# A change to a kernel

A Trainium2 kernel in raw Bass. Each change is traced through the code before it is run; then its result is given, and at the end why.

## The inputs

From the reference program:

~~~python
kernel_name = 'mk_recurrent_d2_jaxref_r8_6fe09d'
~~~

The reference program's inputs, by name, type and shape:

~~~text
L0_attn_x: float32 [2, 512, 256]
L0_attn_norm_scale: float32 [256]
L0_attn_in_proj_w: float32 [256, 1284]
L0_attn_conv_weight: float32 [4, 512]
L0_attn_conv_bias: float32 [512]
L0_attn_A_log: float32 [4]
L0_attn_dt_bias: float32 [4]
L0_attn_D: float32 [512]
L0_attn_out_proj_w: float32 [512, 256]
L0_ffn_gate_w: float32 [8, 256]
L0_ffn_fc1_w: float32 [8, 704, 256]
L0_ffn_fc2_w: float32 [8, 704, 256]
L0_ffn_proj_w: float32 [8, 256, 704]
L1_attn_Wq: float32 [2048, 256]
L1_attn_Wk: float32 [512, 256]
L1_attn_Wv: float32 [512, 256]
L1_attn_Wo: float32 [256, 2048]
L1_ffn_gamma: float32 [256]
L1_ffn_beta: float32 [256]
L1_ffn_weight: float32 [256, 256]
L1_ffn_bias: float32 [256]
L1_ffn_alpha: float32 [256]
~~~

## The kernel

This version passes the check below. Parts that the changes do not touch are left out, as marked.

~~~python
import concourse.bass as bass
from concourse import mybir
from contextlib import ExitStack
F32 = mybir.dt.float32
F32R = mybir.dt.float32r
BF16 = mybir.dt.bfloat16
U32 = mybir.dt.uint32
P = 128
BATCH, SEQ, C = 2, 512, 256
T = BATCH * SEQ
NT = T // P
TB = SEQ // P
KC = C // P
HALF = SEQ
DI, NH = 512, 4
NCH = DI // P
PROJ = 2 * DI + NH + 2 * P
DT0 = 2 * DI
B0, C0 = DT0 + NH, DT0 + NH + P
TAPS = 4
E, I = 8, 704
FULL = I // P
TAIL = I - FULL * P
NTAIL = E * TAIL // P
WM = 3 * C
FC2, PJ = C, 2 * C
H, KVH, HD = 32, 8, 64
GQ = H // KVH
GW = GQ * HD + 2 * HD
NR = GQ + 1
PAIRS = BATCH * GQ // 2
NCOL = P * TB * (TB + 1) // 2
PARAMS = {}
# ... lines 34 to 38 left out
NPARAM = _at
NCONST = 3 * P + E
NCOMB = E + NTAIL
MASKED = -1e30
PROJS = [("ssm", m) for m in range(NCH)] + [("B", 0), ("C", 0)] + [("gate", m) for m in range(NCH)]
POFF = [P * j * (j + 1) // 2 for j in range(TB)]
SCORES = [[(0, 3, 0)], [(0, 2, 0), (0, 0, 3 * P)], [(0, 1, 0), (1, 1, 2 * P)], [(1, 3, 0)], [(1, 2, 0), (1, 0, 3 * P)]]
MASKS = [(3 * P, 3 * P), (2 * P, 2 * P), (P, 0), (3 * P, 3 * P), (2 * P, 2 * P)]
HEADS_AT = (3, 5)
TURNED = [[(0, 0, 0)], [(0, 1, 0), (0, 3, 3 * P)], [(1, 0, 0)], [(1, 1, 0), (1, 3, 3 * P)], [(0, 2, 0), (1, 2, 2 * P)]]
STEPS = 5 * PAIRS
LAG = 6
TO_V = 2
def schedule(last, this, prep_last, prep):
    ready = [(0, 1, "VQ", 0, 0)]
    for t in range(NT):
        n = 2 * t + STEPS - 2 * NT + 1
        ready += [(n, 8, "Q", t, 0), (n + 2, 8.2, "R", t, 0), (n + 5, 6.5, "X", t, 0), (n + 6, 6.5, "X", t, 1)]
    own = [(13, 0, "VO", 0, 0)]
    for r in range(PAIRS):
        for k in range(5):
            n = 5 * r + k
            own += [(n, 2, "S", r, k), (n, 4, "E", r, k), (n + LAG, 3, "T", r, k), (n + LAG + TO_V, 5, "A", r, k)]
        for h in range(2):
            own += [(5 * r + HEADS_AT[h], 5, "N", r, h)]
        own += [(5 * r + 4 + LAG + TO_V + 1, 1, "O", r, 0)]
    for b in range(BATCH):
        for m in range(KC):
            own += [(5 * (2 * b + 1) + 4 + LAG + TO_V + 3 + 2 * m, 8.5, "W", b * KC + m, 0)]
    picked = [(n - late * STEPS, p, late, op, i, k)
              for at, late, wanted in ((own, True, last), (ready, True, prep_last), (own, False, this), (ready, False, prep))
              for n, p, op, i, k in at if wanted and (n >= STEPS) == late]
    return [z[2:] for z in sorted(picked, key=lambda z: z[:2])]
PREP = []
for _late, _op, _i, _k in schedule(False, False, False, True):
    PREP += [(_op, _i, _k)] + ([("F", _i, 0)] if _op == "Q" and _i < 6 else [])
TAKEN_EARLY = sum(z[0] == "X" for z in PREP)
LATE_W = sum(z[1] == "W" for z in schedule(True, False, False, False))
def layered_kernel(nc, x, params, consts, select, rope, w_in, w_out, w_moe, w_moe_tail, w_qkv, w_o, w_sign, out):
    ALU = mybir.AluOpType
    ACT = mybir.ActivationFunctionType
    AX = mybir.AxisListType
    ctx = ExitStack()
    with ctx:
        def sem(name):
            return ctx.enter_context(nc.semaphore(name))
        def sb(name, shape, dt=F32, scope=ctx):
            return scope.enter_context(nc.sbuf_tensor(name, shape, dt))
        bank = [ctx.enter_context(nc.psum_tensor(f"bank{i}", [P, HALF], F32)) for i in range(8)]
        cst = sb("cst", [P, NCONST])
        ident, upto, after = cst[:, 0:P], cst[:, P:2 * P], cst[:, 2 * P:3 * P]
# ... lines 90 to 100 left out
        def col(name, i=0):
            return par[:, PARAMS[name][0] + i:PARAMS[name][0] + i + 1]
        def cols(name):
            return par[:, PARAMS[name][0]:PARAMS[name][0] + PARAMS[name][1]]
# ... lines 105 to 130 left out
        BT = sb("BT", [P, T], F32, s1)
        CT = sb("CT", [P, T], F32, s1)
# ... lines 133 to 168 left out
        s3 = ExitStack()
        prob = sb("prob", [P, 2, 2, NCOL], F32, s3)
        before = prob[:, :, :, :].rearrange("p s h n -> p (s h n)")
# ... lines 172 to 189 left out
        id_r = sb("id_r", [P, P], F32R, s3)
        rot = sb("rot", [P, 2, NR, HD], F32, s3)
        qkr = sb("qkr", [P, 2, NR, HD], F32, s3)
        qk_hl = sb("qk_hl", [P, 2, NR + 1, 2, HD], F32R, s3)
        qT = sb("qT", [P, 2, GQ, T], F32R, s3)
        kT = sb("kT", [P, 2, 2, T], F32R, s3)
        v_hi = sb("v_hi", [P, 2, NT, 3 * HD], F32R, s3)
        v_lo = sb("v_lo", [P, 2, NT, 3 * HD], F32R, s3)
        nmax = sb("nmax", [P, 2, 2, TB], F32, s3)
        rsum = sb("rsum", [P, 2, 2, TB], F32, s3)
        rinv = sb("rinv", [P, 2, 2, TB], F32, s3)
        p_hi = sb("p_hi", [P, 4, HALF], F32R, s3)
        p_lo = sb("p_lo", [P, 4, HALF], F32R, s3)
        o_hi = sb("o_hi", [P, 2, 2, HALF], F32R, s3)
        o_lo = sb("o_lo", [P, 2, 2, HALF], F32R, s3)
        s3.close()
        def sems(names):
            return (sem(n) for n in names.split())
        x_in = [sem(f"x_in{b}") for b in range(BATCH)]
        par_in, cst_in, w_in_in, w_out_in, sel_in, wsg_in, rope_in, qkv_in, wo_in, out_done = sems(
# ... lines 210 to 229 left out
        wcen_ready, wsign_ready, wsT_full, wsT_ready, sign_ready, sign_full, ab_ready, g1_ready, mask_ready, vpad_ready = sems(
            "wcen_ready wsign_ready wsT_full wsT_ready sign_ready sign_full ab_ready g1_ready mask_ready vpad_ready")
        qkvhi_done, qkvlo_done, wohi_done, wolo_done, qkv_full, v_hi_done, b6_free, turned, rope_done = sems(
            "qkvhi_done qkvlo_done wohi_done wolo_done qkv_full v_hi_done b6_free turned rope_done")
        qkhi_done, qklo_done, tq_full, tq_taken = sems("qkhi_done qklo_done tq_full tq_taken")
        score_full, max_ready, exp_done, rinv_ready, prob_ready, pt_full, phi_done, plo_done, av_done = sems(
            "score_full max_ready exp_done rinv_ready prob_ready pt_full phi_done plo_done av_done")
        ohi_done, olo_done, wo_full = sems("ohi_done olo_done wo_full")
        ends = {}
        def end_phase(eng):
            k = ends[eng.engine] = ends.get(eng.engine, 0) + 1
            eng.drain().then_inc(phase_done, 1)
            eng.wait_ge(phase_done, 5 * k)
        def stepper(eng, signal):
            n = [0]
            def then(ins):
                n[0] += 1
                ins.then_inc(signal, 1)
                eng.wait_ge(signal, n[0])
            return then
        vec = nc.vector
        TT, TS, STT = vec.tensor_tensor, vec.tensor_scalar, vec.scalar_tensor_tensor
        pool = nc.gpsimd
        mm = nc.tensor.matmul
        block = ctx.enter_context(nc.Block())
        def carried(c):
            return c - c // TB
# ... lines 257 to 293 left out
        def _(dve):
            then = stepper(dve, vstep)
            def norm_stats(src, ready=None):
                for t in range(NT):
                    if ready:
                        ready(t)
                    ins = vec.bn_stats(stats[:, t, :], src[:, t, :])
                    ins.then_inc(stat_ready, 1)
                dve.wait_ge(stat_ready, NT * norms[0] + NT)
                for t in range(NT):
                    ins = vec.bn_aggr(mv[:, t, :], stats[:, t, :])
                    ins.then_inc(aggr_ready, 1)
                dve.wait_ge(aggr_ready, NT * norms[0] + NT)
                norms[0] += 1
            norms = [0]
            roots = [0]
            def rsqrt_asked(src, eps):
                TS(root_arg, src, eps, None, ALU.add).then_inc(var_ready, 1)
            def rsqrt_made(dst):
                roots[0] += 1
                dve.wait_ge(root_ready, roots[0])
                then(vec.reciprocal(dst, root))
                then(TT(sv[:, 3, :], root_arg, dst, ALU.mult))
                then(TT(sv[:, 3, :], sv[:, 3, :], dst, ALU.mult))
                then(TS(sv[:, 3, :], sv[:, 3, :], -0.5, 1.5, ALU.mult, ALU.add))
                then(TT(dst, dst, sv[:, 3, :], ALU.mult))
            def rsqrt(dst, src, eps):
                rsqrt_asked(src, eps)
                rsqrt_made(dst)
# ... lines 323 to 332 left out
            for src, scale, ready in ((h_tok, sv[:, 7, :], h_ready), (xn_tok, rstd, xn_ready)):
                for t in range(NT):
                    TS(src[:, t, :], x_tok[:, t, :], mv[:, t, 0:1], scale[:, t:t + 1], ALU.subtract, ALU.mult).then_inc(ready, 1)
            for k in range(KC * BATCH):
                b, c = k // KC, k % KC
# ... lines 338 to 381 left out
            def weigh_experts():
                dve.wait_ge(e2_ready, 1)
                then(TS(pr[:, 2, :], pr[:, 1, :], 1.0, None, ALU.add))
                then(vec.reciprocal(pr[:, 3, :], pr[:, 2, :]))
                then(TT(pr[:, 4, :], pr[:, 1, :], pr[:, 3, :], ALU.mult))
                for k in range(2):
                    then(TT(onehot[:, :, k, :], onehot[:, :, k, :],
                            pr[:, 3 + k, :].unsqueeze(2).to_broadcast([P, NT, E]), ALU.mult))
                then(TT(cmb[:, :, :], onehot[:, :, 0, :], onehot[:, :, 1, :], ALU.add))
                then(vec.tensor_copy(cmb_h[:, :, :], cmb[:, :, :]))
                then(vec.tensor_copy(cmb_hl[:, :, 0:E], cmb_h[:, :, :].bitcast(F32)))
                TT(cmb_hl[:, :, E:2 * E], cmb[:, :, :], cmb_h[:, :, :].bitcast(F32), ALU.subtract).then_inc(comb_ready, 1)
# ... lines 394 to 412 left out
            def lower_y(c):
                ts = slice(c * P, (c + 1) * P)
                dve.wait_ge(y_hi_done, c + 1)
                TT(y_lo[:, :, ts], gate[:, :, ts], y_hi[:, :, ts].bitcast(F32), ALU.subtract).then_inc(y_lo_done, 1)
            def residual(b):
                cs = slice(b * HALF, (b + 1) * HALF)
                for m in range(KC):
                    dve.wait_ge(s_full, b * KC + m + 1)
                    TT(sT[:, m, cs], bank[6 * (1 - b) + m][:, :], xnT[:, m, cs], ALU.add).then_inc(s_part, 1)
            def scan_front(c):
# ... lines 423 to 432 left out
                xt = bank[3][:, :].rearrange("p (h q) -> p h q", h=NH)
                TT(x_dt[:, c % 2, :, :], xt, dt[:, c, :].unsqueeze(2).to_broadcast([P, NH, P]), ALU.mult).then_inc(xdt_ready, 1)
                TT(x_end[:, c % 2, :, :], xt, w_end[:, c % 2, :].unsqueeze(2).to_broadcast([P, NH, P]), ALU.mult).then_inc(xend_ready, 1)
            def scan_back(c):
                ts = slice(c * P, (c + 1) * P)
# ... lines 438 to 442 left out
                if c % TB:
                    TT(state[:, :, :], state[:, :, :], added, ALU.add).then_inc(state_ready, 1)
                else:
                    vec.tensor_copy(state[:, :, :], added).then_inc(state_ready, 1)
# ... lines 447 to 466 left out
            def expert(e, chunks):
                for i in range(chunks):
                    for s in range(2):
                        u = e * (2 * FULL) + (2 * i + s)
                        dve.wait_ge(ab_full, u + 1)
                        dve.wait_ge(weighted, u + 1)
                        TT(act_h[:, s, :], act_c[:, s, :], bank[2 + s][:, :], ALU.mult).then_inc(h_made, 1)
                        dve.wait_ge(hhi_done, u + 1)
                        TT(h_lo[:, s, :], act_h[:, s, :], h_hi[:, s, :].bitcast(F32), ALU.subtract).then_inc(hlo_done, 1)
            with dve.Fori(0, E) as e:
                expert(e, FULL)
# ... lines 478 to 483 left out
            for n in range(NT // 2):
                dve.wait_ge(back_full, n + 1)
                xt2 = x_tok[:, 2 * n:2 * n + 2, :]
                TT(xt2, xt2, bank[n][:, :].rearrange("p (t c) -> p t c", c=C), ALU.add).then_inc(x_ready, 1)
            end_phase(dve)
            norm_stats(x_tok)
            rsqrt(rstd, mv[:, :, 1], 1e-5)
            for t in range(NT):
                TS(xn1[:, t, :], x_tok[:, t, :], mv[:, t, 0:1], rstd[:, t:t + 1], ALU.subtract, ALU.mult).then_inc(xn_ready, 1)
            for k in range(KC * BATCH):
                b, c = k // KC, k % KC
                cs = slice(b * HALF, (b + 1) * HALF)
                dve.wait_ge(hi_done, 2 * KC * BATCH + k + 1)
                TT(xnT_lo[:, c, cs], bank[k][:, :], xnT_hi[:, c, cs].bitcast(F32), ALU.subtract).then_inc(lo_done, 1)
            def gating(part):
                if part == 0:
                    dve.wait_ge(xn_ready, 2 * NT)
                    norm_stats(xn1)
                    rsqrt_asked(mv[:, :, 1], 1e-5)
                elif part == 1:
                    rsqrt_made(rrms)
                    for t in range(NT):
                        TS(xn2[:, t, :], xn1[:, t, :], mv[:, t, 0:1], rrms[:, t:t + 1], ALU.subtract, ALU.mult).then_inc(h_ready, 1)
                elif part == 2:
                    dve.wait_ge(wsg_in, 16)
                    then(vec.reduce_sum(wst[:, :, 0:1], wsg[:, :, :], axis=AX.X))
                    then(TS(wst[:, :, 1:2], wst[:, :, 0:1], 1.0 / C, None, ALU.mult))
                    for m in range(KC):
                        TS(wcen[:, m, :], wsg[:, m, :], wst[:, m, 1:2], None, ALU.subtract).then_inc(wcen_ready, 1)
                    TT(ab[:, :], cols("alpha"), cols("bias"), ALU.mult).then_inc(ab_ready, 1)
            def prep_v(g, a, t, qk_bank):
                tt = g * NT + t
                sl, hd2 = t % 2, HD // 2
                cosv = rp[:, t % TB, 0, :].unsqueeze(1).to_broadcast([P, NR, HD])
                sinv = rp[:, t % TB, 1, :].unsqueeze(1).to_broadcast([P, NR, HD])
                qk = qk_bank[:, 0:NR * HD].rearrange("p (h d) -> p h d", d=HD)
                dve.wait_ge(v_hi_done, tt + 1)
                if not isinstance(tt, int) or tt > 1:
                    dve.wait_ge(qklo_done, tt - 1)
                TT(qkr[:, sl, :, :], qk, cosv, ALU.mult)
                TT(rot[:, sl, :, 0:hd2], qk[:, :, hd2:HD], sinv[:, :, 0:hd2], ALU.mult)
                TT(rot[:, sl, :, hd2:HD], qk[:, :, 0:hd2], sinv[:, :, hd2:HD], ALU.mult).then_inc(turned, 1)
                TT(v_lo[:, a, t, HD:2 * HD], qk_bank[:, NR * HD:GW], v_hi[:, a, t, HD:2 * HD].bitcast(F32),
                   ALU.subtract).then_inc(b6_free, 1)
            def attend(now, now_set, steps):
                for late, op, i, k in steps:
                    g, a = (now - 1, 1 - now_set) if late else (now, now_set)
                    q = g * PAIRS + i
                    u = q * 5 + k
                    if op == "S":
                        bk = bank[(i + k) % 2]
                        dve.wait_ge(score_full, u + 1)
                        segs = SCORES[k]
                        if k == 2:
                            vec.tensor_reduce(out=nmax[:, i % 2, :, 1:2], in_=bk[:, :].rearrange("p (h n) -> p h n", h=2),
                                              op=ALU.max, axis=AX.X, negate=True).then_inc(max_ready, 1)
                        else:
                            for h, j, at in segs:
                                ins = vec.tensor_reduce(out=nmax[:, i % 2, h, j:j + 1], in_=bk[:, at:at + (j + 1) * P],
                                                        op=ALU.max, axis=AX.X, negate=True)
                            ins.then_inc(max_ready, 1)
                    elif op == "N":
                        dve.wait_ge(exp_done, q * 5 + (HEADS_AT[k] + 2))
                        vec.reciprocal(rinv[:, i % 2, k, :], rsum[:, i % 2, k, :]).then_inc(rinv_ready, 1)
                    elif op == "T":
                        b_ = (i + k) % 4
                        dve.wait_ge(phi_done, u + 1)
                        TT(p_lo[:, b_, :], bank[2 + b_ % 2][:, :], p_hi[:, b_, :].bitcast(F32), ALU.subtract).then_inc(plo_done, 1)
                    elif op == "O":
                        b, m = i // 2, i % 2
                        dve.wait_ge(ohi_done, q + 1)
                        TT(o_lo[:, b, m, :], bank[4 + m][:, :], o_hi[:, b, m, :].bitcast(F32), ALU.subtract).then_inc(olo_done, 1)
                    elif op == "W":
                        b, m = i // KC, i % KC
                        cs = slice(b * HALF, (b + 1) * HALF)
                        dve.wait_ge(wo_full, g * (BATCH * KC) + (i + 2))
                        TT(sT[:, m, cs], sT[:, m, cs], bank[6][:, :], ALU.add).then_inc(b6_free, 1)
                    elif op == "Q":
                        prep_v(g + 1, 1 - a, i, bank[6])
            dve.wait_ge(rope_in, 16)
            for op, i, k in PREP:
                if op == "Q":
                    prep_v(0, 0, i, bank[i % 3])
                elif op == "F":
                    gating(i)
            dve.wait_ge(vpad_ready, 5)
            attend(0, 0, schedule(False, True, True, True))
            with dve.Fori(0, KVH // 2 - 1) as gp:
                for a in range(2):
                    attend(gp * 2 + (1 + a), 1 - a, schedule(True, True, True, True))
            attend(KVH - 1, 1, schedule(True, True, True, False))
            attend(KVH, 0, schedule(True, False, False, False))
# ... lines 576 to 581 left out
            for n in range(NT // 2):
                dve.wait_ge(back_full, NT // 2 + n + 1)
                xt2 = x_tok[:, 2 * n:2 * n + 2, :]
                TT(xt2, xt2, bank[n][:, :].rearrange("p (t c) -> p t c", c=C), ALU.add).then_inc(x_ready, 1)
        @block.scalar
        def _(act):
            actv = nc.scalar.activation
            def root(n):
                act.wait_ge(var_ready, n + 1)
                actv(sv[:, 2, :], sv[:, 0, :], ACT.Sqrt).then_inc(root_ready, 1)
# ... lines 592 to 634 left out
            def upper_y(c):
                ts = slice(c * P, (c + 1) * P)
                act.wait_ge(y_ready, c + 1)
                actv(y_hi[:, :, ts], gate[:, :, ts], ACT.Copy).then_inc(y_hi_done, 1)
# ... lines 639 to 668 left out
            def split_hi(slot, n, arrived):
                act.wait_ge(slot_in[slot], arrived)
                act.wait_ge(hslot_free, n * 2 + 2)
                actv(w_hi[:, slot, :], wraw[:, slot, :], ACT.Copy).then_inc(whi_done, 1)
# ... lines 673 to 678 left out
            def expert(e, chunks, tail_next):
                for i in range(chunks):
                    for s in range(2):
                        u = e * (2 * FULL) + (2 * i + s)
                        act.wait_ge(ab_full, u + 1)
                        actv(act_s[:, s, :], bank[s][:, :], ACT.Silu).then_inc(silu_done, 1)
                        if s == 0 and (i + 2 < chunks or tail_next):
                            j = i + 2
                            split_hi(j % FULL, e * FULL + j, (e + (1 + j // FULL)) * 16)
                        act.wait_ge(h_made, u + 1)
                        act.wait_ge(hslot_free, u + (2 * FULL - 1))
                        actv(h_hi[:, s, :], act_h[:, s, :], ACT.Copy).then_inc(hhi_done, 1)
# ... lines 691 to 710 left out
            def gating(part):
                if part == 0:
                    root(3)
                elif part == 2:
                    for m in range(KC):
                        act.wait_ge(wcen_ready, m + 1)
                        actv(wsg[:, m, :], wcen[:, m, :], ACT.Sign).then_inc(wsign_ready, 1)
                elif part == 3:
                    for k in range(KC * BATCH):
                        b, c = k // KC, k % KC
                        act.wait_ge(tr_full, 3 * KC * BATCH + k + 1)
                        actv(signT[:, c, b * HALF:(b + 1) * HALF], bank[4 + k % 3][:, :], ACT.Sign, scale=col("gamma", c),
                             bias=col("beta", c)).then_inc(sign_ready, 1)
                elif part == 4:
                    act.wait_ge(wsT_full, 1)
                    actv(wsT[:, :, :], bank[4 + KC * BATCH % 3][:, :].rearrange("p (k o) -> p k o", k=KC), ACT.Copy).then_inc(wsT_ready, 1)
                elif part == 5:
                    act.wait_ge(ab_ready, 1)
                    for n in range(KC * BATCH):
                        m, s = n // 2, n % 2
                        act.wait_ge(sign_full, n + 1)
                        actv(g1T[:, m, s * HALF:(s + 1) * HALF], bank[4 + (KC * BATCH + 1 + n) % 3][:, :], ACT.Silu,
                             scale=col("alpha", m), bias=ab[:, m:m + 1]).then_inc(g1_ready, 1)
            def weights_q(g):
                act.wait_ge(qkv_in, g * 16 + 16)
                if not isinstance(g, int) or g:
                    act.wait_ge(qkv_full, g * NT)
                actv(qkv_hi[:, :, :], qkv_raw[:, :, :], ACT.Copy).then_inc(qkvhi_done, 1)
            def prep_copy(g, a, t, qk_bank):
                tt = g * NT + t
                act.wait_ge(qkv_full, tt + 1)
                if t == 0 and not (isinstance(g, int) and g <= 1):
                    act.wait_ge(av_done, (g - 1) * STEPS + (4 - STEPS // 2))
                if t == TB and not (isinstance(g, int) and g <= 1):
                    act.wait_ge(av_done, (g - 1) * STEPS + 4)
                actv(v_hi[:, a, t, HD:2 * HD], qk_bank[:, NR * HD:GW], ACT.Copy).then_inc(v_hi_done, 1)
            def prep_hi(g, t):
                tt = g * NT + t
                act.wait_ge(rope_done, tt + 1)
                if not isinstance(tt, int) or tt > 1:
                    act.wait_ge(tq_full, tt * 2 - 2)
                actv(qk_hl[:, t % 2, 0:NR, 0, :], qkr[:, t % 2, :, :], ACT.Copy)
                actv(qk_hl[:, t % 2, NR, 0, :], qkr[:, t % 2, GQ, :], ACT.Copy).then_inc(qkhi_done, 1)
            def prep_take(g, a, t, k, turn_bank):
                tt = g * NT + t
                act.wait_ge(tq_full, tt * 2 + (1 + k))
                dst = qT[:, a, :, t * P:(t + 1) * P] if k == 0 else kT[:, a, :, t * P:(t + 1) * P]
                n = GQ if k == 0 else 2
                actv(dst, turn_bank[:, 0:n * P].rearrange("p (h n) -> p h n", n=P), ACT.Copy,
                     scale=1.0 if k == 0 else HD ** -0.5).then_inc(tq_taken, 1)
            def attend(now, now_set, steps):
                for late, op, i, k in steps:
                    g, a = (now - 1, 1 - now_set) if late else (now, now_set)
                    q = g * PAIRS + i
                    u = q * 5 + k
                    if op == "E":
                        bk = bank[(i + k) % 2]
                        act.wait_ge(max_ready, u + 1)
                        if k == 0 and (not isinstance(g, int) or q > 1):
                            act.wait_ge(pt_full, q * 5 - 5)
                        for h, j, at in SCORES[k]:
                            ins = actv(prob[:, i % 2, h, POFF[j]:POFF[j] + (j + 1) * P], bk[:, at:at + (j + 1) * P], ACT.Exp,
                                       bias=nmax[:, i % 2, h, j:j + 1], accum_out=rsum[:, i % 2, h, j:j + 1])
                        ins.then_inc(exp_done, 1)
                    elif op == "T":
                        b_ = (i + k) % 4
                        act.wait_ge(pt_full, u + 1)
                        act.wait_ge(av_done, u + 1)
                        actv(p_hi[:, b_, :], bank[2 + b_ % 2][:, :], ACT.Copy).then_inc(phi_done, 1)
                    elif op == "O":
                        b, m = i // 2, i % 2
                        act.wait_ge(av_done, q * 5 + 9)
                        if m == 0 and not (isinstance(g, int) and b * KC + g * (BATCH * KC) <= 1):
                            act.wait_ge(wo_full, g * (BATCH * KC) + (b * KC - 1))
                        actv(o_hi[:, b, m, :], bank[4 + m][:, :], ACT.Copy).then_inc(ohi_done, 1)
                    elif op == "VO":
                        act.wait_ge(wo_in, g * 16 + 16)
                        act.wait_ge(wo_full, g * (BATCH * KC) + 1)
                        actv(wo_hi[:, :, :], wo_raw[:, :, :], ACT.Copy).then_inc(wohi_done, 1)
                    elif op == "VQ":
                        weights_q(g + 1)
                    elif op == "Q":
                        prep_copy(g + 1, 1 - a, i, bank[6])
                    elif op == "R":
                        prep_hi(g + 1, i)
                    elif op == "X":
                        prep_take(g + 1, 1 - a, i, k, bank[7])
            act.sem_inc(exp_done, 2)
            act.wait_ge(vpad_ready, 4)
            for op, i, k in PREP:
                if op == "Q":
                    prep_copy(0, 0, i, bank[i % 3])
                elif op == "R":
                    prep_hi(0, i)
                elif op == "X":
# ... lines 806 to 815 left out
        def _(gp_):
            GT = pool.tensor_tensor
            gp_.wait_ge(w_in_hi_done, 1)
            GT(w_in_lo[:, :, :], w_in_sb[:, :, :], w_in_hi[:, :, :].bitcast(F32), ALU.subtract).then_inc(w_in_ready, 1)
            gp_.wait_ge(w_out_hi_done, 1)
            GT(w_out_lo[:, :, :], w_out_sb[:, :, :], w_out_hi[:, :, :].bitcast(F32), ALU.subtract).then_inc(w_out_ready, 1)
            def first_tap(b):
                for m in range(NCH):
                    gp_.wait_ge(ssm_in, b * NCH + m + 1)
                    pool.tensor_scalar(xs[:, m, b * HALF:(b + 1) * HALF], ssm[:, m, TAPS - 1:TAPS - 1 + SEQ],
                                       col("conv_w", m * TAPS + TAPS - 1), col("conv_b", m), ALU.mult, ALU.add).then_inc(conv_start, 1)
            for b in range(BATCH):
                first_tap(b)
            gp_.wait_ge(dt_ready, 1)
            def decay(c):
                if c > 1:
                    gp_.wait_ge(decay_full, c - 1)
                GT(decay_in[:, c % 2, :, :], upto.unsqueeze(1).to_broadcast([P, NH, P]),
                   dts[:, 7, c, :].unsqueeze(2).to_broadcast([P, NH, P]), ALU.mult).then_inc(decay_ready, 1)
            decay(0)
            for c in range(NT):
                ts = slice(c * P, (c + 1) * P)
                if c + 1 < NT:
                    decay(c + 1)
                gp_.wait_ge(exps_ready, c + 1)
                gp_.wait_ge(cbm_ready, c + 1)
                if c > 1:
                    gp_.wait_ge(y_full, c - 1)
                GT(mix[:, c % 2, :, :], within[:, c % 2, :, :], cbm[:, c % 2, :].unsqueeze(1).to_broadcast([P, NH, P]),
                   ALU.mult).then_inc(mix_ready, 1)
# ... lines 846 to 849 left out
            def split_lo(slot, n):
                gp_.wait_ge(whi_done, n + 1)
                GT(w_lo[:, slot, :], wraw[:, slot, :], w_hi[:, slot, :].bitcast(F32), ALU.subtract).then_inc(wlo_done, 1)
            split_lo(0, 0)
            split_lo(1, 1)
            gp_.wait_ge(spread_a, NCOMB)
            gp_.wait_ge(spread_v, NCOMB)
            def expert(e, chunks, tail_next):
                for i in range(chunks):
                    which = bass.ds(e, 1) if chunks == FULL else slice(E + i, E + i + 1)
                    for s in range(2):
                        u = e * (2 * FULL) + (2 * i + s)
                        gp_.wait_ge(silu_done, u + 1)
                        gp_.sem_inc(silu_seen, 1)
                        GT(act_c[:, s, :], act_s[:, s, :], comb[:, which, s * HALF:(s + 1) * HALF].rearrange("p a n -> p (a n)"),
                           ALU.mult).then_inc(weighted, 1)
                        if s == 0 and (i + 2 < chunks or tail_next):
                            split_lo((i + 2) % FULL, e * FULL + (i + 2))
            with gp_.Fori(0, E) as e:
                expert(e, FULL, True)
            expert(E, NTAIL, False)
            end_phase(gp_)
            pool.memset(v_hi[:, :, :, 0:HD].bitcast(F32), 0.0).then_inc(vpad_ready, 1)
            pool.memset(v_hi[:, :, :, 2 * HD:3 * HD].bitcast(F32), 0.0).then_inc(vpad_ready, 1)
            pool.memset(v_lo[:, :, :, 2 * HD:3 * HD].bitcast(F32), 0.0).then_inc(vpad_ready, 1)
            pool.memset(v_lo[:, :, :, 0:HD].bitcast(F32), 0.0).then_inc(vpad_ready, 1)
            pool.memset(sT[:, :, :], 0.0).then_inc(vpad_ready, 1)
            def weights_q(g):
                gp_.wait_ge(qkvhi_done, g + 1)
                GT(qkv_lo[:, :, :], qkv_raw[:, :, :], qkv_hi[:, :, :].bitcast(F32), ALU.subtract).then_inc(qkvlo_done, 1)
            def prep_rope(g, t):
                tt = g * NT + t
                gp_.wait_ge(turned, tt + 1)
                GT(qkr[:, t % 2, :, :], qkr[:, t % 2, :, :], rot[:, t % 2, :, :], ALU.add).then_inc(rope_done, 1)
            def prep_lo(g, t):
                tt = g * NT + t
                gp_.wait_ge(qkhi_done, tt + 1)
                GT(qk_hl[:, t % 2, 0:NR, 1, :], qkr[:, t % 2, :, :], qk_hl[:, t % 2, 0:NR, 0, :].bitcast(F32),
                   ALU.subtract).then_inc(qklo_done, 1)
            def attend(now, now_set, steps):
                for late, op, i, k in steps:
                    g, a = (now - 1, 1 - now_set) if late else (now, now_set)
                    q = g * PAIRS + i
                    if op == "N":
                        gp_.wait_ge(rinv_ready, q * 2 + (k + 1))
                        for j in range(TB):
                            seg = prob[:, i % 2, k, POFF[j]:POFF[j] + (j + 1) * P]
                            ins = GT(seg, seg, rinv[:, i % 2, k, j:j + 1].to_broadcast([P, (j + 1) * P]), ALU.mult)
                        ins.then_inc(prob_ready, 1)
                    elif op == "VO":
                        gp_.wait_ge(wohi_done, g + 1)
                        GT(wo_lo[:, :, :], wo_raw[:, :, :], wo_hi[:, :, :].bitcast(F32), ALU.subtract).then_inc(wolo_done, 1)
                    elif op == "VQ":
                        weights_q(g + 1)
                    elif op == "Q":
                        prep_rope(g + 1, i)
                    elif op == "R":
                        prep_lo(g + 1, i)
# ... lines 908 to 920 left out
        def _(pe):
            def tr(dst, src):
                return nc.tensor.transpose(dst, src, ident)
            def split3(dst, w_h, w_l, m_h, m_l, start, stop):
                mm(dst, w_l, m_h, start=start, stop=False)
                mm(dst, w_h, m_l, start=False, stop=False)
                return mm(dst, w_h, m_h, start=False, stop=stop)
# ... lines 928 to 971 left out
            def out_product(b):
                cs = slice(b * HALF, (b + 1) * HALF)
                pe.wait_ge(w_out_ready, 1)
                pe.wait_ge(y_lo_done, (b + 1) * TB)
                for m in range(KC):
                    for k in range(NCH):
                        ins = split3(bank[6 * (1 - b) + m][:, :], w_out_hi[:, k, m * P:(m + 1) * P], w_out_lo[:, k, m * P:(m + 1) * P],
                                     y_hi[:, k, cs], y_lo[:, k, cs], k == 0, k == NCH - 1)
                    ins.then_inc(s_full, 1)
# ... lines 981 to 983 left out
            def scan_front(c):
# ... lines 985 to 991 left out
                mm(bank[0][:, :], after, dec, start=True, stop=True)
                mm(bank[1][:, :], ones[:, :], dec, start=True, stop=True).then_inc(decay_full, 1)
                if c:
                    pe.wait_ge(cbm_ready, c)
                mm(bank[2][:, 0:P], BT[:, ts], CT[:, ts], start=True, stop=True).then_inc(cb_full, 1)
                pe.wait_ge(xs_ready, (c // TB + 1) * NCH)
                if c:
# ... lines 999 to 1046 left out
            def in_products(slot, s):
                cs = slice(s * HALF, (s + 1) * HALF)
                for bk, at in ((bank[s], 0), (bank[2 + s], FC2)):
                    for c in range(KC):
                        w = slice(at + c * P, at + (c + 1) * P)
                        ins = split3(bk[:, :], w_hi[:, slot, w], w_lo[:, slot, w], xnT_hi[:, c, cs], xnT_lo[:, c, cs],
                                     c == 0, c == KC - 1)
                ins.then_inc(ab_full, 1)
# ... lines 1055 to 1057 left out
            def expert(e, chunks, tail_next):
                for i in range(chunks):
                    for s in range(2):
                        u = e * (2 * FULL) + (2 * i + s)
                        if i + 1 < chunks or tail_next:
                            if s == 0:
                                pe.wait_ge(wlo_done, e * FULL + (i + 2))
                            pe.wait_ge(h_made, u + 1)
                            in_products((i + 1) % FULL, s)
                        pe.wait_ge(hlo_done, u + 1)
                        last = chunks == NTAIL and i == chunks - 1
                        for m in range(KC):
                            w = slice(PJ + m * P, PJ + (m + 1) * P)
                            ins = split3(bank[4 + 2 * m + s][:, :], w_hi[:, i, w], w_lo[:, i, w], h_hi[:, s, :], h_lo[:, s, :], False, last)
                        ins.then_inc(hslot_free, 1)
# ... lines 1073 to 1082 left out
            def turn_norm(k, src, ready, bk):
                b, c = k // KC, k % KC
                pe.wait_ge(ready, NT + (b + 1) * TB)
                for t in range(TB):
                    ins = tr(bk[:, t * P:(t + 1) * P], src[:, b * TB + t, c * P:(c + 1) * P])
                ins.then_inc(tr_full, 1)
# ... lines 1089 to 1091 left out
            def gating(part):
                if part == 3:
                    for k in range(KC * BATCH):
                        if k >= 3:
                            pe.wait_ge(sign_ready, k - 2)
                        turn_norm(k, xn2, h_ready, bank[4 + k % 3])
                elif part == 4:
                    pe.wait_ge(wsign_ready, KC)
                    pe.wait_ge(sign_ready, KC * BATCH - 2)
                    for k in range(KC):
                        for m in range(KC):
                            ins = tr(bank[4 + KC * BATCH % 3][:, (k * KC + m) * P:(k * KC + m + 1) * P], wsg[:, m, k * P:(k + 1) * P])
                    ins.then_inc(wsT_full, 1)
                elif part == 5:
                    pe.wait_ge(wsT_ready, 1)
                    pe.wait_ge(sign_ready, KC * BATCH)
                    for n in range(KC * BATCH):
                        m, s = n // 2, n % 2
                        if n >= 3:
                            pe.wait_ge(g1_ready, n - 2)
                        for c in range(KC):
                            ins = mm(bank[4 + (KC * BATCH + 1 + n) % 3][:, :], wsT[:, c, m * P:(m + 1) * P],
                                     signT[:, c, s * HALF:(s + 1) * HALF], start=c == 0, stop=c == KC - 1)
                        ins.then_inc(sign_full, 1)
            def prep_qkv(g, t, event, qk_bank):
                if t == 0:
                    pe.wait_ge(qkvlo_done, g + 1)
                if not isinstance(event, int) or event > 0:
                    pe.wait_ge(b6_free, event)
                for c in range(KC):
                    ts = slice(t * P, (t + 1) * P)
                    ins = split3(qk_bank[:, 0:GW], xnT_hi[:, c, ts], xnT_lo[:, c, ts], qkv_hi[:, c, :], qkv_lo[:, c, :],
                                 c == 0, c == KC - 1)
                ins.then_inc(qkv_full, 1)
            def prep_turn(g, t, k, ahead, turn_bank):
                tt = g * NT + t
                if k == 0:
                    pe.wait_ge(qklo_done, tt + 1)
                if not isinstance(tt, int) or tt * 2 + k > ahead:
                    pe.wait_ge(tq_taken, tt * 2 + (k - ahead))
                flat = qk_hl[:, t % 2, :, :, :].rearrange("p h a d -> p (h a d)")
                for j in range(GQ if k == 0 else 2):
                    at = j * P if k == 0 else GQ * P + j * HD
                    ins = mm(turn_bank[:, j * P:(j + 1) * P], flat[:, at:at + P], id_r[:, :], start=True, stop=True)
                ins.then_inc(tq_full, 1)
            def attend(now, now_set, steps):
# ... lines 1138 to 1142 left out
                for late, op, i, k in steps:
# ... lines 1144 to 1160 left out
                    elif op == "T":
                        if k in (0, 2):
                            pe.wait_ge(prob_ready, q * 2 + (1 if k == 0 else 2))
                        pe.wait_ge(plo_done, u + 1)
                        for h, j, at in TURNED[k]:
                            for r in range(j, TB):
                                ins = tr(bank[2 + (i + k) % 2][:, at + (r - j) * P:at + (r - j + 1) * P],
                                         prob[:, i % 2, h, POFF[r] + j * P:POFF[r] + (j + 1) * P])
                        ins.then_inc(pt_full, 1)
                    elif op == "A":
                        pe.wait_ge(plo_done, u + 3)
                        if k == 0:
                            pe.wait_ge(olo_done, q + 1)
                        b_ = (i + k) % 4
                        for h, j, at in TURNED[k]:
                            n = (TB - j) * P
                            dst = bank[4 + i % 2][:, j * P:j * P + n]
                            vs = slice(HD, 3 * HD) if h == 0 else slice(0, 2 * HD)
                            last = k == 4 and h == 1
                            ins = split3(dst, v_hi[:, a, b * TB + j, vs], v_lo[:, a, b * TB + j, vs], p_hi[:, b_, at:at + n],
                                         p_lo[:, b_, at:at + n], k == 0, last)
                        ins.then_inc(av_done, 1)
                    elif op == "W":
                        m = i % KC
                        b = i // KC
                        pe.wait_ge(wolo_done, g + 1)
                        pe.wait_ge(olo_done, g * PAIRS + (2 * b + 4))
                        pe.wait_ge(b6_free, event + done6)
                        done6 += 1
                        for c in range(2):
                            ins = split3(bank[6][:, :], wo_hi[:, c, m * P:(m + 1) * P], wo_lo[:, c, m * P:(m + 1) * P],
                                         o_hi[:, b, c, :], o_lo[:, b, c, :], c == 0, c == 1)
                        ins.then_inc(wo_full, 1)
                    elif op == "Q":
                        prep_qkv(g + 1, i, event + done6, bank[6])
                        done6 += 1
                    elif op == "X":
                        prep_turn(g + 1, i, k, 0, bank[7])
            pe.sem_inc(plo_done, 2)
            pe.sem_inc(olo_done, 2)
            pe.sem_inc(av_done, 4)
            pe.sem_inc(wo_full, 1)
            pe.wait_ge(mask_ready, 3)
            for op, i, k in PREP:
                if op == "Q":
                    prep_qkv(0, i, i - 2, bank[i % 3])
# ... lines 1207 to 1230 left out
    after = p[:, None] > p[None, :]
# ... lines 1232 to 1245 left out
def kernel(**inputs):
# ... lines 1247 to 1250 left out
    def by_column(v):
        return v.reshape(-1, P).T
    def rows(v):
        return np.broadcast_to(v, (P, v.shape[0]))
# ... lines 1255 to 1264 left out
    def chunks(f, n):
        return f.reshape(n, P, KC, P).transpose(0, 3, 2, 1).reshape(n, P, C)
# ... lines 1267 to 1282 left out
    args = [nc.dram_tensor(k, v.shape, mybir.dt.from_np(v.dtype), kind="ExternalInput").ap() for k, v in sent.items()]
    args.append(nc.dram_tensor("out_x", (T, C), F32, kind="ExternalOutput").ap())
# ... lines 1285 to 1288 left out
~~~

## The check

Each version is built for the chip and then run in the instruction-level simulator with its race detector on. The run must end, and the outputs must be finite and agree with the reference within bounds. A version can fail by a data race, a semaphore race, a deadlock, NaN or inf, wrong values, a read of memory that it has not written, or a refusal by the build. The simulator fills memory that was never written with NaN and refuses most reads of bytes that still belong to an earlier tile.

## Change 1, to the kernel above

~~~diff
--- before.py
+++ after.py
@@ -45,7 +45,7 @@
 SCORES = [[(0, 3, 0)], [(0, 2, 0), (0, 0, 3 * P)], [(0, 1, 0), (1, 1, 2 * P)], [(1, 3, 0)], [(1, 2, 0), (1, 0, 3 * P)]]
 MASKS = [(3 * P, 3 * P), (2 * P, 2 * P), (P, 0), (3 * P, 3 * P), (2 * P, 2 * P)]
 HEADS_AT = (3, 5)
-TURNED = [[(0, 0, 0)], [(0, 1, 0), (0, 3, 3 * P)], [(1, 0, 0)], [(1, 1, 0), (1, 3, 3 * P)], [(0, 2, 0), (1, 2, 2 * P)]]
+TURNED = [[(0, 0, 0)], [(0, 1, 0), (0, 3, 3 * P)], [(0, 2, 0), (1, 2, 2 * P)], [(1, 0, 0)], [(1, 1, 0), (1, 3, 3 * P)]]
 STEPS = 5 * PAIRS
 LAG = 6
 TO_V = 2
@@ -54,17 +54,18 @@
     for t in range(NT):
         n = 2 * t + STEPS - 2 * NT + 1
         ready += [(n, 8, "Q", t, 0), (n + 2, 8.2, "R", t, 0), (n + 5, 6.5, "X", t, 0), (n + 6, 6.5, "X", t, 1)]
-    own = [(13, 0, "VO", 0, 0)]
+    own = [(14, 0, "VO", 0, 0)]
     for r in range(PAIRS):
         for k in range(5):
             n = 5 * r + k
             own += [(n, 2, "S", r, k), (n, 4, "E", r, k), (n + LAG, 3, "T", r, k), (n + LAG + TO_V, 5, "A", r, k)]
         for h in range(2):
             own += [(5 * r + HEADS_AT[h], 5, "N", r, h)]
-        own += [(5 * r + 4 + LAG + TO_V + 1, 1, "O", r, 0)]
+        own += [(5 * r + 2 + LAG + TO_V + 1, 1, "O", r, 0), (5 * r + 4 + LAG + TO_V + 1, 1, "O", r, 1)]
+        own += [(5 * r + 4 + LAG + TO_V + 2, 1, "H", r, 0)]
     for b in range(BATCH):
         for m in range(KC):
-            own += [(5 * (2 * b + 1) + 4 + LAG + TO_V + 3 + 2 * m, 8.5, "W", b * KC + m, 0)]
+            own += [(5 * (2 * b + 1) + 4 + LAG + TO_V + 4 + 2 * m, 8.5, "W", b * KC + m, 0)]
     picked = [(n - late * STEPS, p, late, op, i, k)
               for at, late, wanted in ((own, True, last), (ready, True, prep_last), (own, False, this), (ready, False, prep))
               for n, p, op, i, k in at if wanted and (n >= STEPS) == late]
@@ -193,13 +194,14 @@
         qk_hl = sb("qk_hl", [P, 2, NR + 1, 2, HD], F32R, s3)
         qT = sb("qT", [P, 2, GQ, T], F32R, s3)
         kT = sb("kT", [P, 2, 2, T], F32R, s3)
-        v_hi = sb("v_hi", [P, 2, NT, 3 * HD], F32R, s3)
-        v_lo = sb("v_lo", [P, 2, NT, 3 * HD], F32R, s3)
+        v_hl = sb("v_hl", [P, 2, NT, 3, HD], F32R, s3)
         nmax = sb("nmax", [P, 2, 2, TB], F32, s3)
         rsum = sb("rsum", [P, 2, 2, TB], F32, s3)
         rinv = sb("rinv", [P, 2, 2, TB], F32, s3)
         p_hi = sb("p_hi", [P, 4, HALF], F32R, s3)
         p_lo = sb("p_lo", [P, 4, HALF], F32R, s3)
+        half = sb("half", [P, HALF], F32, s3)
+        o_sum = sb("o_sum", [P, 2, HALF], F32, s3)
         o_hi = sb("o_hi", [P, 2, 2, HALF], F32R, s3)
         o_lo = sb("o_lo", [P, 2, 2, HALF], F32R, s3)
         s3.close()
@@ -234,7 +236,7 @@
         qkhi_done, qklo_done, tq_full, tq_taken = sems("qkhi_done qklo_done tq_full tq_taken")
         score_full, max_ready, exp_done, rinv_ready, prob_ready, pt_full, phi_done, plo_done, av_done = sems(
             "score_full max_ready exp_done rinv_ready prob_ready pt_full phi_done plo_done av_done")
-        ohi_done, olo_done, wo_full = sems("ohi_done olo_done wo_full")
+        half_done, osum_done, ohi_done, olo_done, wo_full = sems("half_done osum_done ohi_done olo_done wo_full")
         ends = {}
         def end_phase(eng):
             k = ends[eng.engine] = ends.get(eng.engine, 0) + 1
@@ -523,7 +525,7 @@
                 TT(qkr[:, sl, :, :], qk, cosv, ALU.mult)
                 TT(rot[:, sl, :, 0:hd2], qk[:, :, hd2:HD], sinv[:, :, 0:hd2], ALU.mult)
                 TT(rot[:, sl, :, hd2:HD], qk[:, :, 0:hd2], sinv[:, :, hd2:HD], ALU.mult).then_inc(turned, 1)
-                TT(v_lo[:, a, t, HD:2 * HD], qk_bank[:, NR * HD:GW], v_hi[:, a, t, HD:2 * HD].bitcast(F32),
+                TT(v_hl[:, a, t, 1, :], qk_bank[:, NR * HD:GW], v_hl[:, a, t, 0, :].bitcast(F32),
                    ALU.subtract).then_inc(b6_free, 1)
             def attend(now, now_set, steps):
                 for late, op, i, k in steps:
@@ -550,9 +552,11 @@
                         dve.wait_ge(phi_done, u + 1)
                         TT(p_lo[:, b_, :], bank[2 + b_ % 2][:, :], p_hi[:, b_, :].bitcast(F32), ALU.subtract).then_inc(plo_done, 1)
                     elif op == "O":
-                        b, m = i // 2, i % 2
-                        dve.wait_ge(ohi_done, q + 1)
-                        TT(o_lo[:, b, m, :], bank[4 + m][:, :], o_hi[:, b, m, :].bitcast(F32), ALU.subtract).then_inc(olo_done, 1)
+                        hs = slice(k * HD, (k + 1) * HD)
+                        if k == 0 and (not isinstance(g, int) or q > 1):
+                            dve.wait_ge(olo_done, q - 1)
+                        dve.wait_ge(half_done, q * 2 + (k + 1))
+                        TT(o_sum[hs, i % 2, :], bank[4 + k][hs, :], half[hs, :], ALU.add).then_inc(osum_done, 1)
                     elif op == "W":
                         b, m = i // KC, i % KC
                         cs = slice(b * HALF, (b + 1) * HALF)
@@ -566,7 +570,7 @@
                     prep_v(0, 0, i, bank[i % 3])
                 elif op == "F":
                     gating(i)
-            dve.wait_ge(vpad_ready, 5)
+            dve.wait_ge(vpad_ready, 1)
             attend(0, 0, schedule(False, True, True, True))
             with dve.Fori(0, KVH // 2 - 1) as gp:
                 for a in range(2):
@@ -743,7 +747,8 @@
                     act.wait_ge(av_done, (g - 1) * STEPS + (4 - STEPS // 2))
                 if t == TB and not (isinstance(g, int) and g <= 1):
                     act.wait_ge(av_done, (g - 1) * STEPS + 4)
-                actv(v_hi[:, a, t, HD:2 * HD], qk_bank[:, NR * HD:GW], ACT.Copy).then_inc(v_hi_done, 1)
+                actv(v_hl[:, a, t, 0:3:2, :], qk_bank[:, NR * HD:GW].unsqueeze(1).to_broadcast([P, 2, HD]),
+                     ACT.Copy).then_inc(v_hi_done, 1)
             def prep_hi(g, t):
                 tt = g * NT + t
                 act.wait_ge(rope_done, tt + 1)
@@ -778,11 +783,14 @@
                         act.wait_ge(av_done, u + 1)
                         actv(p_hi[:, b_, :], bank[2 + b_ % 2][:, :], ACT.Copy).then_inc(phi_done, 1)
                     elif op == "O":
+                        act.wait_ge(av_done, q * 5 + (7 + 2 * k))
+                        actv(half[k * HD:(k + 1) * HD, :], bank[4 + k][(1 - k) * HD:(2 - k) * HD, :], ACT.Copy).then_inc(half_done, 1)
+                    elif op == "H":
                         b, m = i // 2, i % 2
-                        act.wait_ge(av_done, q * 5 + 9)
+                        act.wait_ge(osum_done, q * 2 + 4)
                         if m == 0 and not (isinstance(g, int) and b * KC + g * (BATCH * KC) <= 1):
                             act.wait_ge(wo_full, g * (BATCH * KC) + (b * KC - 1))
-                        actv(o_hi[:, b, m, :], bank[4 + m][:, :], ACT.Copy).then_inc(ohi_done, 1)
+                        actv(o_hi[:, b, m, :], o_sum[:, m, :], ACT.Copy).then_inc(ohi_done, 1)
                     elif op == "VO":
                         act.wait_ge(wo_in, g * 16 + 16)
                         act.wait_ge(wo_full, g * (BATCH * KC) + 1)
@@ -796,7 +804,6 @@
                     elif op == "X":
                         prep_take(g + 1, 1 - a, i, k, bank[7])
             act.sem_inc(exp_done, 2)
-            act.wait_ge(vpad_ready, 4)
             for op, i, k in PREP:
                 if op == "Q":
                     prep_copy(0, 0, i, bank[i % 3])
@@ -869,10 +876,6 @@
                 expert(e, FULL, True)
             expert(E, NTAIL, False)
             end_phase(gp_)
-            pool.memset(v_hi[:, :, :, 0:HD].bitcast(F32), 0.0).then_inc(vpad_ready, 1)
-            pool.memset(v_hi[:, :, :, 2 * HD:3 * HD].bitcast(F32), 0.0).then_inc(vpad_ready, 1)
-            pool.memset(v_lo[:, :, :, 2 * HD:3 * HD].bitcast(F32), 0.0).then_inc(vpad_ready, 1)
-            pool.memset(v_lo[:, :, :, 0:HD].bitcast(F32), 0.0).then_inc(vpad_ready, 1)
             pool.memset(sT[:, :, :], 0.0).then_inc(vpad_ready, 1)
             def weights_q(g):
                 gp_.wait_ge(qkvhi_done, g + 1)
@@ -896,6 +899,10 @@
                             seg = prob[:, i % 2, k, POFF[j]:POFF[j] + (j + 1) * P]
                             ins = GT(seg, seg, rinv[:, i % 2, k, j:j + 1].to_broadcast([P, (j + 1) * P]), ALU.mult)
                         ins.then_inc(prob_ready, 1)
+                    elif op == "H":
+                        gp_.wait_ge(ohi_done, q + 1)
+                        GT(o_lo[:, i // 2, i % 2, :], o_sum[:, i % 2, :], o_hi[:, i // 2, i % 2, :].bitcast(F32),
+                           ALU.subtract).then_inc(olo_done, 1)
                     elif op == "VO":
                         gp_.wait_ge(wohi_done, g + 1)
                         GT(wo_lo[:, :, :], wo_raw[:, :, :], wo_hi[:, :, :].bitcast(F32), ALU.subtract).then_inc(wolo_done, 1)
@@ -1169,22 +1176,22 @@
                         ins.then_inc(pt_full, 1)
                     elif op == "A":
                         pe.wait_ge(plo_done, u + 3)
-                        if k == 0:
-                            pe.wait_ge(olo_done, q + 1)
+                        if k in (0, 2):
+                            pe.wait_ge(osum_done, q * 2 + (1 + k // 2))
                         b_ = (i + k) % 4
                         for h, j, at in TURNED[k]:
                             n = (TB - j) * P
-                            dst = bank[4 + i % 2][:, j * P:j * P + n]
-                            vs = slice(HD, 3 * HD) if h == 0 else slice(0, 2 * HD)
-                            last = k == 4 and h == 1
-                            ins = split3(dst, v_hi[:, a, b * TB + j, vs], v_lo[:, a, b * TB + j, vs], p_hi[:, b_, at:at + n],
-                                         p_lo[:, b_, at:at + n], k == 0, last)
+                            dst = bank[4 + h][:, j * P:j * P + n]
+                            v = v_hl[:, a, b * TB + j, h:h + 2, :].rearrange("p z d -> p (z d)")
+                            first, last = (k, j) in ((0, 0), (2, 2)) and h == k // 2, (h, j) in ((0, 2), (1, 3))
+                            mm(dst, v, p_hi[:, b_, at:at + n], start=first, stop=False, skip_group_check=True)
+                            ins = mm(dst, v, p_lo[:, b_, at:at + n], start=False, stop=last, skip_group_check=True)
                         ins.then_inc(av_done, 1)
                     elif op == "W":
                         m = i % KC
                         b = i // KC
                         pe.wait_ge(wolo_done, g + 1)
-                        pe.wait_ge(olo_done, g * PAIRS + (2 * b + 4))
+                        pe.wait_ge(olo_done, g * PAIRS + (2 * b + 2))
                         pe.wait_ge(b6_free, event + done6)
                         done6 += 1
                         for c in range(2):
@@ -1197,7 +1204,7 @@
                     elif op == "X":
                         prep_turn(g + 1, i, k, 0, bank[7])
             pe.sem_inc(plo_done, 2)
-            pe.sem_inc(olo_done, 2)
+            pe.sem_inc(osum_done, 2)
             pe.sem_inc(av_done, 4)
             pe.sem_inc(wo_full, 1)
             pe.wait_ge(mask_ready, 3)
~~~

### Trace

**Step 1. Inventory.**
- `TURNED`: the (0,2)/(1,2) entry moves from k=4 to k=2.
- `schedule`: VO 13→14. O splits into (r,0) at 5r+11 and (r,1) at 5r+13. A new H sits at 5r+14, and W moves one step later.
- Buffers: `v_hi`, `v_lo` become `v_hl [P,2,NT,3,HD]`; `half` and `o_sum` are new.
- Semaphores: `half_done` and `osum_done` are new; PE pre-increments `osum_done` by 2 in place of `olo_done`.
- `prep_v` and `prep_copy` write `v_hl`. Four memsets go, and the `vpad_ready` waits become 1 on DVE and none on ACT.
- O on ACT and DVE; H on ACT and Pool.
- A on PE: bank 4+h, two matmuls each, new start/stop flags and waits. W waits on `olo_done` at 2b+2.

**Step 2. Space.** `v_hi`+`v_lo` took 2·2·8·192·4 = 24576 B per partition. `v_hl` takes 12288, `half` 2048 and `o_sum` 4096. `s3` shrinks by 6144 B, so its range stays within bytes it already owned. `end_phase` drains every engine before phase 3, so moved addresses meet no earlier-phase accesses.

**Step 3. Are all three `v_hl` slots written before reading?** ACT writes `0:3:2`, slots 0 and 2, from a [P,2,64] broadcast of PSUM columns 320:384; output and input have the same shape. DVE writes slot 1 after `dve.wait_ge(v_hi_done, tt + 1)`. The A matmul reads `h:h+2`: [hi,lo] for h=0 and [lo,hi] for h=1, contiguous, 128 columns. No padding slot remains, so the dropped memsets have no reader. A waits on `plo_done`, which DVE raises after all that group's `prep_v` in its FIFO. For reuse two groups later, t=0 waits for `av_done` (g-1)·20-6, which with the pre-increment of 4 is all ten batch-0 A steps of g-2. t=4 covers the rest.

**Step 4. Removed `vpad_ready` waits.** Pool now increments once, after the `sT` memset; DVE waits for 1 before attend. ACT's wait for 4 guarded only the v padding as printed. Whether an unprinted line waits on `vpad_ready` cannot be read here.

**Step 5. Arithmetic of A.** For h=0, bank 4 rows 0:64 hold v_hi·(p_hi+p_lo) and rows 64:128 hold v_lo·(p_hi+p_lo). For h=1 in bank 5 the halves swap. ACT k=0 copies bank 4 rows 64:128 to `half[0:64]`; DVE adds bank 4 rows 0:64. k=1 copies bank 5 rows 0:64 to `half[64:128]`; DVE adds rows 64:128. Each head lands where the old packed output had it, with an extra lo·lo term. DVE has only one PSUM input, and its two inputs start on the same partition.

**Step 6. Start flags: does bank 5 keep stale data?** `first` holds for (k,j)=(0,0), h=0 and for (2,2), h=1. At k=2, h=1 the start matmul covers bank 5 columns 256:512 only. At k=3, (1,0) covers 0:512 with start=False. The Trainium skill's PSUM page says a first matmul clears written bits over the whole 2 KiB bank in every quadrant written. With 128 output rows, that is all four. Columns 0:256 are then overwritten and 256:512 accumulate; the following p_lo matmul accumulates everywhere. k=4 adds (1,1) and (1,3). Bank 4 starts full width at (0,0); the k=2 entry with h=0 does not restart, as h≠k//2. `last` falls on (0,2) for bank 4 and (1,3) for bank 5, each that bank's final entry. The groups are in separate banks, so neither clears the other.

**Step 7. T with the new order.** k=0 and 1 use head 0 only; k=2 now uses both heads, and PE waits for `prob_ready` 2q+2 there. N(r,1) is at 5r+5 and T(r,2) at 5r+8. The two k=2 segments fill 0:256 and 256:512, matching A's `at` and n=256.

**Step 8. Bank 4/5 reuse.** A(q,0) waits `osum_done` 2q+1; less the pre-increment this is 2q-1, the head-0 sum of q-1. A(q,2), first to touch bank 5, needs 2q real, the head-1 sum of q-1. Each sum follows ACT's copy through `half_done`. ACT O(q,0) needs `av_done` 5q+7, real 5q+3, so A(0..2) are complete; after that PE writes only bank 5 until the next pair, where A(q+1,0) waits. O(q,1) needs 5q+5 real. For q=0 the pre-increment opens the gates: is gating still reading bank 5? A waits on plo, which follows ACT's phi behind the gating activations in FIFO order. That closes it.

**Step 9. `half`, `o_sum`, `o_hi`, `o_lo`.** ACT overwrites `half` for q after A(q,2), which followed both sums of q-1. DVE writes `o_sum[i%2]` after `olo_done` q-1, so Pool's H(q-2) is done, and ACT's read precedes it through `ohi_done`. q=0,1 have no wait and no earlier reader; q=2 needs 1, q=31 needs 30. ACT H waits `osum_done` 2q+4, real 2q+2: both halves written. For o_hi, i=2 waits wo_full 4g+1, real 4g: all W of g-1. i=0 waits 4g-1, real 4g-2: W 0 and 1 of g-1. W waits olo 4g+2b+2 without pre-increment, which is H(2b+1). Pool's H touches SBUF only, so it is legal.

**Step 10. Deadlock by steps.** A(r,2) 5r+10 → O(r,0) 5r+11; A(r,4) 5r+12 → O(r,1) 5r+13 → H 5r+14. O(r-1,0) is at 5r+6, before A(r,0) at 5r+8; O(r-1,1) is at 5r+8, before A(r,2) at 5r+10. H(1) at 19 precedes W at 21; H(3) at 29 precedes W at 31. Late W runs at steps 1, 3, 11, 13, and VO at 14 waits for the last. ACT runs VO (priority 0) before H(0) at 14, and W(3) needs only H(3) at late step 9. No cycle appears. Does Pool run the final late list? The old N(3,1) at n=20 was already late, so its last call must handle it; the call lines are unprinted.

**Step 11. Bank 6 order.** Q is at 5, 7, …, 19. Q(11) now precedes W at 11, but every engine sorts identically and PE counts by `done6`. All four W stay late, so `LATE_W` remains 4. The base `event` in attend is left out; its counts are unchanged.

**Step 12. Weighing.** No fault was found. The riskiest new access is the partial-width start into bank 5, closed by the whole-bank clearing of written bits and `osum_done` 2q+2. Residual doubt lies in the builder's acceptance of `skip_group_check=True` and unprinted waits. The forecast is a pass.

Verdict before the run: it passes the check (chance of passing: 84 in 100).

### Result

The version passed the check. It also gave the right result on a Trainium2 chip.

## Why change 1 passed

A near version deadlocked:

~~~text
DeadlockException: Deadlock detected!
simulate(): machine quiescent with 20 timeline(s) still parked — deadlock:
  Core 0: DVE waits for ACT, ACT waits for PE, PE waits for DVE.
  The program has branches, so an instruction said to be still to come may never run.
  Core 0: DVE is stuck at I-1252 (TensorTensor, kernel.py:559): half_done (Sem227) is 9 and 
~~~

From that version to this one:

~~~diff
--- before.py
+++ after.py
@@ -55,5 +55,5 @@
         n = 2 * t + STEPS - 2 * NT + 1
         ready += [(n, 8, "Q", t, 0), (n + 2, 8.2, "R", t, 0), (n + 5, 6.5, "X", t, 0), (n + 6, 6.5, "X", t, 1)]
-    own = [(13, 0, "VO", 0, 0)]
+    own = [(14, 0, "VO", 0, 0)]
     for r in range(PAIRS):
         for k in range(5):
~~~

The tightest place is the weight swap on ACT. `VO` waits for `wo_full` at `g * (BATCH * KC) + 1`; after the pre-increment of 1 that is all four W of the earlier group. The change moves W(3) from late step 12 to late step 13, and `own = [(14, 0, "VO", 0, 0)]` moves the swap behind it.

The near version keeps VO at 13, priority 0, so it heads ACT's step 13. Behind it in ACT's queue are O(0,1) (priority 1) and Q(4) (priority 8), both at step 13. PE issues Q(4) before W(3) (priority 8.5), and W(3) waits on `b6_free` for bank 6. That increment comes from DVE's `prep_v` for Q(4), queued behind DVE's O(0,1), which waits for ACT's `half`. So ACT waits for PE, PE for DVE and DVE for ACT, as the message says. The printed `half_done` of 9 fits g=1, q=4, k=1, which needs 10; the cut message does not print that number, and the ACT and PE waits are likely ones.

With VO at 14, ACT finishes O(0,1) and Q(4) first, DVE frees bank 6, and W(3) runs. The kernel before the change could keep 13 because its W(3) ran at late step 12. The rule is from the code: an engine's queue is in order, so a wait must not precede work its producer needs.

The trace in hindsight. The forecast was right. Step 10 decided it: it placed late W at 1, 3, 11 and 13 and VO at 14 waiting for the last. It is false where it says "W(3) needs only H(3) at late step 9": W also waits for `wolo_done` and for `b6_free`, the latter through Q(4) at step 13, which needs ACT and DVE. Thus the bank-6 edge that deadlocks the near version was not followed; step 11 checked bank 6 only for equal sorting and the counts (`done6`, `LATE_W`, the base `event`), and named the order of Q and W at step 11 but not at step 13. The other recounted numbers hold. Step 4's unprinted waits, step 8's gating order, step 10's last Pool call and step 11's event base rested partly on left-out lines; the pass settles them and `skip_group_check=True` for this check.

To carry over. When a change shifts steps in a shared static schedule, take each wait that sits early in an engine's queue and follow its producer through every wait, shared-bank releases included, checking that none needs work queued behind that first wait.
